# A change to a kernel

A Trainium2 kernel in raw Bass. Each change is traced through the code before it is run; then its result is given, and at the end why.

## The inputs

From the reference program:

~~~python
kernel_name = 'mk_dlrm_tower_d1_rec_r8_55f27a'
~~~

The reference program's inputs, by name, type and shape:

~~~text
r_dense_proj: float32 [2048, 128]
ids: int32 [2048, 26]
tbl_0: float32 [1000, 128]
tbl_1: float32 [1000, 128]
tbl_2: float32 [12500, 128]
tbl_3: float32 [1000, 128]
tbl_4: float32 [1250, 128]
tbl_5: float32 [125000, 128]
tbl_6: float32 [1250, 128]
tbl_7: float32 [12500, 128]
tbl_8: float32 [1000, 128]
tbl_9: float32 [1250, 128]
tbl_10: float32 [12500, 128]
tbl_11: float32 [1000, 128]
tbl_12: float32 [12500, 128]
tbl_13: float32 [1000, 128]
tbl_14: float32 [1250, 128]
tbl_15: float32 [1000, 128]
tbl_16: float32 [1250, 128]
tbl_17: float32 [12500, 128]
tbl_18: float32 [1000, 128]
tbl_19: float32 [12500, 128]
tbl_20: float32 [1000, 128]
tbl_21: float32 [1250, 128]
tbl_22: float32 [12500, 128]
tbl_23: float32 [1250, 128]
tbl_24: float32 [1000, 128]
tbl_25: float32 [1000, 128]
W_top1: float32 [607, 512]
b_top1: float32 [512]
W_top2: float32 [512, 256]
b_top2: float32 [256]
W_top3: float32 [256, 1]
~~~

## The kernel

This version passes the check below.

~~~python
from contextlib import ExitStack
import numpy as np
import concourse.bass as bass
from concourse import mybir
F32 = mybir.dt.float32
F32R = mybir.dt.float32r
I32 = mybir.dt.int32
ACT = mybir.ActivationFunctionType
ALU = mybir.AluOpType
P = 128
D = 128
TABLES = 26
VECS = TABLES + 1
LOOKUPS = 8
LOOK_ROWS = 1000
LOOK_K = 125
LOOK_CH = LOOK_ROWS // LOOK_K
UNIT_CH = LOOK_CH // 2
SLOTS = 4
GATHERS = TABLES - LOOKUPS
ROWS = 1 + GATHERS
ROW = 28
HALF = ROW // 2
FOLD = HALF - 1
QUAD = 32
PAIRS = VECS * (VECS - 1) // 2
CHUNKS = 3
CHUNK = PAIRS // CHUNKS
GROUP = 4
GROUPS = -(-ROWS // GROUP)
DVE_GROUPS = (2,)
ACT_GROUPS = (0, 1, 3, 4)
PARTS = LOOKUPS - 1
GRAM_PARTS = tuple(QUAD * n // PARTS for n in range(PARTS + 1))
H1, H2 = 512, 256
def pair_rows(fields):
    vector = [0] + [1 + f for f in fields]
    rows = []
    for i in range(FOLD):
        for p in range(VECS):
            a, b = (p, i + HALF) if p < i + HALF else (i, p - FOLD)
            a, b = sorted((vector[a], vector[b]))
            rows.append(a * VECS - a * (a + 1) // 2 + b - a - 1)
    return np.array(rows)
def build(nc, dense, ids, look_ids, tables, look_tables, w1_dense, w1_pairs, b1, w2, b2, w3,
          fold_mask, identity, row_numbers, out):
    batch = dense.shape[0]
    tiles = batch // P
    pairs = tiles // 2
    assert tiles % 2 == 0 and pairs >= 3 and len(tables) == GATHERS and GROUPS == 5
    PAIR = 2 * P
    with ExitStack() as ctx:
        def sb(name, shape, dt=F32):
            return ctx.enter_context(nc.sbuf_tensor(name, shape, dt))
        def psum(name, shape):
            return ctx.enter_context(nc.psum_tensor(name, shape, F32))
        def sem(name):
            return ctx.enter_context(nc.semaphore(name))
        ids_sb = [sb(f"ids{j}", [P, GATHERS], I32) for j in range(2)]
        vecs = [sb(f"vecs{j}", [P, ROWS, D]) for j in range(2)]
        vecs_T = [sb(f"vecs_T{j}", [D, P, ROW]) for j in range(2)]
        raw = [sb(f"raw{k}", [P, LOOK_CH * D]) for k in range(2)]
        look_hi = sb("look_hi", [LOOK_K, LOOKUPS, LOOK_CH, D], F32R)
        look_lo = sb("look_lo", [LOOK_K, LOOKUPS, LOOK_CH, D], F32R)
        assert LOOKUPS % 2 == 0 and LOOKUPS % SLOTS == 0
        STEP_IDS = LOOKUPS // 2
        step_ids = [sb(f"step_ids{a}", [P, STEP_IDS, PAIR], I32) for a in range(2)]
        onehot = sb("onehot", [LOOK_K, SLOTS, UNIT_CH, PAIR], F32R)
        looked = sb("looked", [D, LOOKUPS, PAIR])
        row_no = sb("row_no", [P, LOOK_CH])
        gram_rows = sb("gram_rows", [P, 2, FOLD, QUAD])
        pair_rows_sb = sb("pair_rows_sb", [P, PAIRS])
        dense_hi, dense_lo = sb("dense_hi", [D, PAIR], F32R), sb("dense_lo", [D, PAIR], F32R)
        pairs_hi, pairs_lo = sb("pairs_hi", [P, CHUNKS, PAIR], F32R), sb("pairs_lo", [P, CHUNKS, PAIR], F32R)
        h1_hi, h1_lo = sb("h1_hi", [P, H1 // P, PAIR], F32R), sb("h1_lo", [P, H1 // P, PAIR], F32R)
        h2_T = sb("h2_T", [P, H2 // P, PAIR])
        y_row = sb("y_row", [1, PAIR])
        w1_hi, w1_lo = sb("w1_hi", [P, 1 + CHUNKS, H1], F32R), sb("w1_lo", [P, 1 + CHUNKS, H1], F32R)
        w2_hi, w2_lo = sb("w2_hi", [P, H1 // P, H2], F32R), sb("w2_lo", [P, H1 // P, H2], F32R)
        b2_sb = sb("b2_sb", [P, H2 // P])
        w3_sb = sb("w3_sb", [P, H2 // P])
        ident = sb("ident", [P, P])
        mask = sb("mask", [P, FOLD, FOLD], I32)
        vec_dve = psum("vec_dve", [P, GROUP, P])
        vec_act = [psum(f"vec_act{j}", [P, GROUP, P]) for j in range(2)]
        gram = psum("gram", [P, QUAD, QUAD])
        small = psum("small", [P, 512])
        hid1 = psum("hid1", [P, 2, PAIR])
        hid1_end = gram[:, 0:QUAD // 2, :].rearrange("p g n -> p (g n)").rearrange("p (c b) -> p c b", c=2)
        look_ps = psum("look_ps", [D, 512])[:, 0:PAIR]
        pairs_ps = small[:, 0:CHUNKS * P].rearrange("p (c b) -> p c b", c=CHUNKS)
        hid2 = small[:, :].rearrange("p (c b) -> p c b", c=H2 // P)
        y_ps = small[0:1, 0:PAIR]
        ids_in = [sem(f"ids_in{j}") for j in range(2)]
        dense_in = [sem(f"dense_in{j}") for j in range(2)]
        gathered = [sem(f"gathered{j}") for j in range(2)]
        step_ids_in = [sem(f"step_ids_in{a}") for a in range(2)]
        raw_in = [sem(f"raw_in{k}") for k in range(2)]
        raw_high, raw_split = sem("raw_high"), sem("raw_split")
        onehot_made, onehot_used, looked_up, merged = sem("onehot_made"), sem("onehot_used"), sem("looked_up"), sem("merged")
        gather_begun, fold_begun = sem("gather_begun"), sem("fold_begun")
        ident_in, weights_in, mask_in, row_no_in = sem("ident_in"), sem("weights_in"), sem("mask_in"), sem("row_no_in")
        dve_set, w1d_summed = sem("dve_set"), sem("w1d_summed")
        turned_dve, turned_act = sem("turned_dve"), sem("turned_act")
        copied_dve, copied_act = sem("copied_dve"), sem("copied_act")
        dense_high, dense_split = sem("dense_high"), sem("dense_split")
        gram_ready, gram_turned = sem("gram_ready"), sem("gram_turned")
        half_copied, folded = sem("half_copied"), sem("folded")
        pairs_ready, pairs_high, pairs_split = sem("pairs_ready"), sem("pairs_high"), sem("pairs_split")
        h1_ready, h1_high, h1_split = sem("h1_ready"), sem("h1_high"), sem("h1_split")
        h2_ready, h2_copied = sem("h2_ready"), sem("h2_copied")
        y_ready, y_copied, y_out = sem("y_ready"), sem("y_copied"), sem("y_out")
        def at(n):
            return bass.ds(n * P, P)
        def two_parts(tile, k):
            return tile[0:k, :].rearrange("p (c n) -> p c n", c=2)
        def item_count(n):
            return 16 * (n // 2 + 1 + (n >= W1_PAIRS2 and n % 2 == W1_PAIRS2 % 2))
        def positive(n):
            return not isinstance(n, int) or n > 0
        W1_DENSE, W1_PAIRS01, W1_PAIRS2, W2 = range(LOOKUPS, LOOKUPS + 4)
        ITEMS = LOOKUPS + 4
        FIRST_TURN = 4
        def units(a):
            return [(i, (a * LOOKUPS + i) // 2, (a * LOOKUPS + i) % 2) for i in range(LOOKUPS)]
        with nc.Block() as block:
            @block.sync
            def _(sp):
                def load(t, j):
                    if positive(t - 1):
                        sp.wait_ge(turned_act, len(ACT_GROUPS) * (t - 1))
                    sp.dma_start(ids_sb[j][:, :], ids[at(t), :]).then_inc(ids_in[j], 16)
                    sp.dma_start(vecs[j][:, 0, :], dense[at(t), :]).then_inc(dense_in[j], 16)
                def load_step(s, a, pair):
                    if positive(s - 1):
                        sp.wait_ge(onehot_made, LOOKUPS * (s - 1))
                    first = a * LOOKUPS // 2
                    src = look_ids[first:first + STEP_IDS, bass.ds(pair * PAIR, PAIR)]
                    sp.dma_start(step_ids[a][:, :, :],
                                 src.unsqueeze(0).broadcast_to([P, STEP_IDS, PAIR])).then_inc(step_ids_in[a], 16)
                def load_raw(n):
                    if n >= 2:
                        sp.wait_ge(raw_split, n - 1)
                    if n < LOOKUPS:
                        dst, src = raw[n % 2][0:LOOK_K, :], look_tables[n].rearrange("(p c) d -> p (c d)", c=LOOK_CH)
                    elif n == W1_DENSE:
                        dst, src = two_parts(raw[n % 2], D), w1_dense.rearrange("(c k) n -> k c n", k=D)
                    elif n == W1_PAIRS01:
                        dst, src = two_parts(raw[n % 2], CHUNK), w1_pairs[0:2 * CHUNK, :].rearrange("(c k) n -> k c n", k=CHUNK)
                    elif n == W1_PAIRS2:
                        dst, src = raw[n % 2][0:CHUNK, 0:H1], w1_pairs[2 * CHUNK:3 * CHUNK, :]
                    else:
                        dst = raw[n % 2][:, :].rearrange("p (c n) -> p c n", c=H1 // P)
                        src = w2.rearrange("(c k) n -> k c n", k=P)
                    sp.dma_start(dst, src).then_inc(raw_in[n % 2], 16)
                load(0, 0)
                load_raw(0)
                sp.dma_start(row_no[:, :], row_numbers).then_inc(row_no_in, 16)
                load_step(0, 0, 0)
                load_raw(1)
                load_step(1, 1, 0)
                load(1, 1)
                sp.dma_start(ident[:, :], identity).then_inc(ident_in, 16)
                for n in range(2, LOOKUPS):
                    load_raw(n)
                load_step(2, 0, 1)
                sp.dma_start(mask[:, :, :].rearrange("p i q -> p (i q)"), fold_mask).then_inc(mask_in, 16)
                sp.dma_start(b2_sb[:, :], b2).then_inc(weights_in, 16)
                sp.dma_start(w3_sb[:, :], w3).then_inc(weights_in, 16)
                load_raw(W1_DENSE)
                load_raw(W1_PAIRS01)
                load_step(3, 1, 1)
                load(2, 0)
                load_raw(W1_PAIRS2)
                sp.dma_start(raw[W1_PAIRS2 % 2][CHUNK:CHUNK + 1, 0:H1], b1).then_inc(raw_in[W1_PAIRS2 % 2], 16)
                load(3, 1)
                load_raw(W2)
                with sp.Fori(2, pairs) as r:
                    load_step(2 * r, 0, r)
                    load_step(2 * r + 1, 1, r)
                    load(2 * r, 0)
                    load(2 * r + 1, 1)
                sp.wait_ge(y_out, 16 * pairs)
            @block.gpsimd
            def _(pool):
                def gather(t, j, n):
                    if positive(t - 1):
                        pool.wait_ge(turned_act, len(ACT_GROUPS) * (t - 1))
                    pool.wait_ge(ids_in[j], 16 * n)
                    pool.sem_inc(gather_begun, 1)
                    for k in range(GATHERS):
                        nc.gpsimd.indirect_dma_start(
                            out=vecs[j][:, 1 + k, :], out_offset=None, in_=tables[k],
                            in_offset=bass.IndirectOffsetOnAxis(ap=ids_sb[j][:, k:k + 1], axis=0),
                        ).then_inc(gathered[j], 16)
                gather(0, 0, 1)
                gather(1, 1, 1)
                with pool.Fori(1, pairs) as r:
                    gather(2 * r, 0, r + 1)
                    gather(2 * r + 1, 1, r + 1)
            @block.tensor
            def _(pe):
                def turn_group(t, j, q):
                    if q in DVE_GROUPS:
                        n = len(DVE_GROUPS) * t + DVE_GROUPS.index(q)
                        bank, ready, copied, free = vec_dve, turned_dve, copied_dve, n
                    else:
                        k = ACT_GROUPS.index(q)
                        n = len(ACT_GROUPS) * t + k
                        bank, ready, copied, free = vec_act[k % 2], turned_act, copied_act, n - 1
                    if positive(free):
                        pe.wait_ge(copied, free)
                    for v in range(q * GROUP, min(ROWS, (q + 1) * GROUP)):
                        last = nc.tensor.transpose(bank[:, v - q * GROUP, :], vecs[j][:, v, :], ident[:, :])
                    last.then_inc(ready, 1)
                def look_up(s, a, pair, i):
                    _, f, half = units(a)[i]
                    if isinstance(pair, int) and pair == 0 and half == 0:
                        pe.wait_ge(raw_split, f + 1)
                    pe.wait_ge(onehot_made, LOOKUPS * s + i + 1)
                    if half == 0 and positive(LOOKUPS * pair + f):
                        pe.wait_ge(looked_up, LOOKUPS * pair + f)
                    for c in range(UNIT_CH):
                        ch = half * UNIT_CH + c
                        nc.tensor.matmul(look_ps, look_hi[:, f, ch, :], onehot[:, i % SLOTS, c, :],
                                         start=ch == 0, stop=False)
                        last = nc.tensor.matmul(look_ps, look_lo[:, f, ch, :], onehot[:, i % SLOTS, c, :],
                                                start=False, stop=ch == LOOK_CH - 1)
                    last.then_inc(onehot_used, 1)
                def pairs_out(t, after=None):
                    pe.wait_ge(folded, t + 1)
                    if positive(t):
                        pe.wait_ge(pairs_split, t)
                    if after is not None:
                        pe.wait_ge(y_copied, after)
                    for c in range(CHUNKS):
                        last = nc.tensor.transpose(
                            pairs_ps[0:CHUNK, c, :],
                            pair_rows_sb[:, c * CHUNK:(c + 1) * CHUNK], ident[:, :])
                    last.then_inc(pairs_ready, 1)
                def split_product(psum_out, operands):
                    for n, (w_hi, w_lo, x_hi, x_lo, k, k_lo) in enumerate(operands):
                        nc.tensor.matmul(psum_out, w_lo[0:k], x_hi[0:k], start=n == 0, stop=False)
                        nc.tensor.matmul(psum_out, w_hi[0:k_lo], x_lo[0:k_lo], start=False, stop=False)
                        last = nc.tensor.matmul(psum_out, w_hi[0:k], x_hi[0:k],
                                                start=False, stop=n == len(operands) - 1)
                    return last
                def layer1(m, half, psum_out=hid1):
                    if half == 0:
                        pe.wait_ge(pairs_split, 2 * m + 2)
                        pe.wait_ge(dense_split, 2 * m + 2)
                    if psum_out is hid1 and positive(2 * m + half):
                        pe.wait_ge(h1_split, 2 * m + half)
                    for o in range(2):
                        cols = slice((2 * half + o) * P, (2 * half + o + 1) * P)
                        operands = [(w1_hi[:, 0, cols], w1_lo[:, 0, cols], dense_hi[:, :], dense_lo[:, :], D, D)]
                        for c in range(CHUNKS):
                            k = CHUNK + (c == CHUNKS - 1)
                            operands.append((w1_hi[:, 1 + c, cols], w1_lo[:, 1 + c, cols],
                                             pairs_hi[:, c, :], pairs_lo[:, c, :], k, CHUNK))
                        last = split_product(psum_out[:, o, :], operands)
                    last.then_inc(h1_ready, 1)
                def layer2(m, t):
                    pe.wait_ge(h1_split, 2 * m + 2)
                    pe.wait_ge(pairs_split, t)
                    for o in range(H2 // P):
                        cols = slice(o * P, (o + 1) * P)
                        last = split_product(hid2[:, o, :], [
                            (w2_hi[:, c, cols], w2_lo[:, c, cols], h1_hi[:, c, :], h1_lo[:, c, :], P, P)
                            for c in range(H1 // P)])
                    last.then_inc(h2_ready, 1)
                def layer3(m):
                    pe.wait_ge(h2_copied, m + 1)
                    for c in range(H2 // P):
                        last = nc.tensor.matmul(y_ps, w3_sb[:, c:c + 1], h2_T[:, c, :],
                                                start=c == 0, stop=c == H2 // P - 1)
                    last.then_inc(y_ready, 1)
                def gram_part(j, part):
                    for g in range(GRAM_PARTS[part], GRAM_PARTS[part + 1]):
                        for s in range(P // QUAD):
                            v = vecs_T[j][:, s * QUAD + g, :]
                            last = nc.tensor.matmul(
                                gram[s * QUAD:s * QUAD + VECS, g, 0:2 * FOLD], v[:, 0:VECS],
                                v.rearrange("d (h n) -> d h n", h=2)[:, :, 0:FOLD], start=True, stop=True)
                    return last
                def turn_rows(t, j, pair):
                    pe.wait_ge(dense_in[j], 16 * (pair + 1))
                    pe.wait_ge(gathered[j], 16 * GATHERS * (pair + 1))
                    for q in range(GROUPS):
                        turn_group(t, j, q)
                def wait_for_vecs(t):
                    pe.wait_ge(copied_dve, len(DVE_GROUPS) * (t + 1))
                    pe.wait_ge(copied_act, len(ACT_GROUPS) * (t + 1))
                    pe.wait_ge(merged, t + 1)
                    if positive(t):
                        pe.wait_ge(gram_turned, t)
                def tile(t, j, pair, first=False, mlp=True, look=True):
                    def unit(i):
                        if look:
                            look_up(t + 2, j, pair + 1, i)
                    if not first:
                        turn_rows(t, j, pair)
                        pairs_out(t - 1, after=pair - 1 if j == 0 and positive(pair - 1) else None)
                    unit(0)
                    if mlp and j == 0:
                        layer1(pair - 1, 0)
                    if mlp and j == 1:
                        layer2(pair - 1, t)
                    unit(1)
                    wait_for_vecs(t)
                    gram_part(j, 0)
                    if mlp and j == 0:
                        layer1(pair - 1, 1)
                    if mlp and j == 1:
                        layer3(pair - 1)
                    for part in range(1, PARTS):
                        unit(part + 1)
                        last = gram_part(j, part)
                    last.then_inc(gram_ready, 1)
                pe.wait_ge(ident_in, 16)
                pe.wait_ge(dve_set, 3)
                for i in range(LOOKUPS):
                    look_up(0, 0, 0, i)
                for i in range(LOOKUPS):
                    if i == FIRST_TURN:
                        turn_rows(0, 0, 0)
                    look_up(1, 1, 0, i)
                tile(0, 0, 0, first=True, mlp=False)
                tile(1, 1, 0, mlp=False)
                pe.wait_ge(raw_split, ITEMS)
                pe.wait_ge(weights_in, 2 * 16)
                with pe.Fori(1, pairs - 1) as r:
                    tile(2 * r, 0, r)
                    tile(2 * r + 1, 1, r)
                tile(tiles - 2, 0, pairs - 1, look=False)
                last = tiles - 1
                pairs_out(last - 1)
                layer2(pairs - 2, last)
                layer3(pairs - 2)
                turn_rows(last, 1, pairs - 1)
                wait_for_vecs(last)
                for part in range(PARTS):
                    end = gram_part(1, part)
                end.then_inc(gram_ready, 1)
                pairs_out(last, after=pairs - 1)
                layer1(pairs - 1, 0)
                pe.wait_ge(gram_turned, tiles)
                layer1(pairs - 1, 1, hid1_end)
                layer2(pairs - 1, tiles)
                layer3(pairs - 1)
            def copy_group(engine_copy, bank, j, q):
                lo, hi = q * GROUP, min(ROWS, (q + 1) * GROUP)
                return engine_copy(vecs_T[j][:, :, lo:hi].rearrange("d b v -> d v b"), bank[:, 0:hi - lo, :])
            @block.vector
            def _(dve):
                def turn(t):
                    dve.wait_ge(gram_ready, t + 1)
                    nc.vector.transpose(gram_rows[:, :, :, :].rearrange("p h n m -> p (h n m)"),
                                        gram[:, :, 0:2 * FOLD].rearrange("p g n -> p n g")).then_inc(gram_turned, 1)
                    block_ip = pair_rows_sb[:, :].rearrange("p (i m) -> p i m", i=FOLD)
                    dve.wait_ge(gram_turned, t + 1)
                    if positive(t):
                        dve.wait_ge(pairs_ready, t)
                    nc.vector.tensor_copy(block_ip, gram_rows[:, 1, :, 0:VECS]).then_inc(half_copied, 1)
                    dve.wait_ge(half_copied, t + 1)
                    dve.sem_inc(fold_begun, 1)
                    nc.vector.copy_predicated(block_ip[:, :, HALF:VECS], mask[:, :, :],
                                              gram_rows[:, 0, :, 1:HALF]).then_inc(folded, 1)
                def copy(t, j, k):
                    dve.wait_ge(turned_dve, len(DVE_GROUPS) * t + k + 1)
                    copy_group(nc.vector.tensor_copy, vec_dve, j, DVE_GROUPS[k]).then_inc(copied_dve, 1)
                def make_unit(s, a, i, f, half):
                    if positive(LOOKUPS * s + i + 1 - SLOTS):
                        dve.wait_ge(onehot_used, LOOKUPS * s + i + 1 - SLOTS)
                    for c in range(UNIT_CH):
                        ch = half * UNIT_CH + c
                        last = nc.vector.tensor_scalar(
                            onehot[:, i % SLOTS, c, :], step_ids[a][0:LOOK_K, f - a * LOOKUPS // 2, :],
                            row_no[0:LOOK_K, ch:ch + 1], None, ALU.is_equal)
                    last.then_inc(onehot_made, 1)
                def take_low(n, lo, hi, source):
                    dve.wait_ge(raw_high, n + 1)
                    return nc.vector.tensor_tensor(lo, source, hi.bitcast(F32), ALU.subtract).then_inc(raw_split, 1)
                def pairs_low(t, j):
                    dve.wait_ge(pairs_high, t + 1)
                    at_t = slice(j * P, (j + 1) * P)
                    nc.vector.tensor_tensor(pairs_lo[0:CHUNK, :, at_t], pairs_ps[0:CHUNK, :, :],
                                            pairs_hi[0:CHUNK, :, at_t].bitcast(F32), ALU.subtract).then_inc(pairs_split, 1)
                def dense_low(t, j):
                    dve.wait_ge(dense_high, t + 1)
                    at_t = slice(j * P, (j + 1) * P)
                    nc.vector.tensor_tensor(dense_lo[:, at_t], vecs_T[j][:, :, 0],
                                            dense_hi[:, at_t].bitcast(F32), ALU.subtract).then_inc(dense_split, 1)
                def h1_low(m, half, psum_in=hid1):
                    dve.wait_ge(h1_high, 2 * m + half + 1)
                    outs = slice(2 * half, 2 * half + 2)
                    nc.vector.scalar_tensor_tensor(out=h1_lo[:, outs, :], in0=psum_in[:, :, :], scalar=0.0,
                                                   in1=h1_hi[:, outs, :].bitcast(F32), op0=ALU.max,
                                                   op1=ALU.subtract).then_inc(h1_split, 1)
                def tile(t, j, pair, first=False, mlp=True, look=True):
                    made = units(j)
                    def unit(i):
                        if look:
                            make_unit(t + 2, j, *made[i])
                    if look:
                        dve.wait_ge(step_ids_in[j], 16 * (pair + 2))
                    unit(0)
                    unit(1)
                    if not first:
                        turn(t - 1)
                        copy(t, j, 0)
                        pairs_low(t - 1, 1 - j)
                    unit(2)
                    if j == 1:
                        dense_low(t - 1, 0)
                        dense_low(t, 1)
                    if mlp and j == 0:
                        h1_low(pair - 1, 0)
                    unit(3)
                    unit(4)
                    if mlp and j == 0:
                        h1_low(pair - 1, 1)
                    for i in range(5, LOOKUPS):
                        unit(i)
                nc.vector.memset(gram[:, 0:16, :], 0.0).then_inc(dve_set, 1)
                nc.vector.memset(gram[:, 16:32, :], 0.0).then_inc(dve_set, 1)
                nc.vector.memset(pairs_hi[96:P, CHUNKS - 1, :].bitcast(F32), 1.0).then_inc(dve_set, 1)
                dve.wait_ge(row_no_in, 16)
                for s in range(2):
                    dve.wait_ge(step_ids_in[s], 16)
                    for i, f, half in units(s):
                        if s == 1 and i == FIRST_TURN + 2:
                            copy(0, 0, 0)
                        make_unit(s, s, i, f, half)
                        if half == 0:
                            take_low(f, look_lo[:, f, :, :].rearrange("p c d -> p (c d)"),
                                     look_hi[:, f, :, :].rearrange("p c d -> p (c d)"), raw[f % 2][0:LOOK_K, :])
                tile(0, 0, 0, first=True, mlp=False)
                dve.wait_ge(mask_in, 16)
                both = raw[W1_DENSE % 2]
                dve.wait_ge(raw_in[W1_DENSE % 2], item_count(W1_DENSE))
                nc.vector.tensor_tensor(both[:, 0:H1], both[:, 0:H1], both[:, H1:2 * H1], ALU.add).then_inc(w1d_summed, 1)
                take_low(W1_DENSE, w1_lo[:, 0, :], w1_hi[:, 0, :], both[:, 0:H1])
                take_low(W1_PAIRS01, w1_lo[0:CHUNK, 1:3, :], w1_hi[0:CHUNK, 1:3, :],
                         two_parts(raw[W1_PAIRS01 % 2], CHUNK))
                tile(1, 1, 0, mlp=False)
                take_low(W1_PAIRS2, w1_lo[0:CHUNK + 1, 3, :], w1_hi[0:CHUNK + 1, 3, :],
                         raw[W1_PAIRS2 % 2][0:CHUNK + 1, 0:H1])
                take_low(W2, w2_lo[:, :, :].rearrange("p c n -> p (c n)"),
                         w2_hi[:, :, :].rearrange("p c n -> p (c n)"), raw[W2 % 2][:, :])
                with dve.Fori(1, pairs - 1) as r:
                    tile(2 * r, 0, r)
                    tile(2 * r + 1, 1, r)
                tile(tiles - 2, 0, pairs - 1, look=False)
                last = tiles - 1
                turn(last - 1)
                pairs_low(last - 1, 0)
                copy(last, 1, 0)
                dense_low(last - 1, 0)
                dense_low(last, 1)
                turn(last)
                pairs_low(last, 1)
                h1_low(pairs - 1, 0)
                h1_low(pairs - 1, 1, hid1_end)
            @block.scalar
            def _(act):
                def copy(t, j, k):
                    bank = vec_act[k % 2]
                    act.wait_ge(turned_act, len(ACT_GROUPS) * t + k + 1)
                    if k == 0 and positive(t - 1):
                        act.wait_ge(dense_split, t - 1)
                    copy_group(nc.scalar.copy, bank, j, ACT_GROUPS[k]).then_inc(copied_act, 1)
                def dense_to_high(t, j, copied):
                    act.wait_ge(copied_act, copied)
                    nc.scalar.copy(dense_hi[:, j * P:(j + 1) * P], vecs_T[j][:, :, 0]).then_inc(dense_high, 1)
                def pairs_to_high(t, j):
                    act.wait_ge(pairs_ready, t + 1)
                    nc.scalar.copy(pairs_hi[0:CHUNK, :, j * P:(j + 1) * P], pairs_ps[0:CHUNK, :, :]
                                   ).then_inc(pairs_high, 1)
                def relu1(m, half, psum_in=hid1):
                    act.wait_ge(h1_ready, 2 * m + half + 1)
                    nc.scalar.activation(h1_hi[:, 2 * half:2 * half + 2, :], psum_in[:, :, :], ACT.Relu).then_inc(h1_high, 1)
                def relu2(m):
                    act.wait_ge(h2_ready, m + 1)
                    nc.scalar.activation(h2_T[:, 0, :], hid2[:, 0, :], ACT.Relu, bias=b2_sb[:, 0:1])
                    nc.scalar.activation(h2_T[:, 1, :], hid2[:, 1, :], ACT.Relu,
                                         bias=b2_sb[:, 1:2]).then_inc(h2_copied, 1)
                def result(m):
                    act.wait_ge(y_ready, m + 1)
                    if positive(m):
                        act.wait_ge(y_out, 16 * m)
                    nc.scalar.copy(y_row[0:1, :], y_ps).then_inc(y_copied, 1)
                    act.wait_ge(y_copied, m + 1)
                    act.dma_start(out[0:1, bass.ds(m * PAIR, PAIR)], y_row[0:1, :]).then_inc(y_out, 16)
                def take_looked(s, a, pair, i):
                    _, f, half = units(a)[i]
                    if half == 1:
                        if f == 0 and positive(pair):
                            act.wait_ge(merged, 2 * pair)
                        act.wait_ge(onehot_used, LOOKUPS * s + i + 1)
                        nc.scalar.copy(looked[:, f, :], look_ps).then_inc(looked_up, 1)
                def merge(t, j, pair):
                    act.wait_ge(looked_up, LOOKUPS * (pair + 1))
                    nc.scalar.copy(vecs_T[j][:, :, ROWS:VECS].rearrange("d b v -> d v b"),
                                   looked[:, :, j * P:(j + 1) * P]).then_inc(merged, 1)
                def copies(t, j):
                    for k in range(len(ACT_GROUPS)):
                        copy(t, j, k)
                def merge_pair(pair):
                    merge(2 * pair, 0, pair)
                    merge(2 * pair + 1, 1, pair)
                def dense_pair(pair):
                    dense_to_high(2 * pair, 0, len(ACT_GROUPS) * 2 * pair + 1)
                    dense_to_high(2 * pair + 1, 1, len(ACT_GROUPS) * (2 * pair + 1) + 1)
                def tile(t, j, pair, first=False, mlp=True, look=True):
                    def unit(i):
                        if look:
                            take_looked(t + 2, j, pair + 1, i)
                    if not first:
                        copies(t, j)
                        pairs_to_high(t - 1, 1 - j)
                    unit(0)
                    if j == 0:
                        merge_pair(pair)
                        if mlp:
                            relu1(pair - 1, 0)
                    else:
                        dense_pair(pair)
                        if mlp:
                            relu2(pair - 1)
                    unit(1)
                    if mlp and j == 0:
                        relu1(pair - 1, 1)
                    if mlp and j == 1:
                        result(pair - 1)
                    for i in range(2, LOOKUPS):
                        unit(i)
                def take_high(n, hi, source):
                    act.wait_ge(raw_in[n % 2], item_count(n))
                    nc.scalar.copy(hi, source).then_inc(raw_high, 1)
                def table_to_high(k):
                    take_high(k, look_hi[:, k, :, :].rearrange("p c d -> p (c d)"), raw[k % 2][0:LOOK_K, :])
                ahead = LOOKUPS // 2
                for k in range(ahead):
                    table_to_high(k)
                for s in range(2):
                    for i, f, half in units(s):
                        if s == 1 and i == FIRST_TURN:
                            copies(0, 0)
                        take_looked(s, s, 0, i)
                        if half == 1 and f + ahead < LOOKUPS:
                            table_to_high(f + ahead)
                tile(0, 0, 0, first=True, mlp=False)
                act.wait_ge(w1d_summed, 1)
                take_high(W1_DENSE, w1_hi[:, 0, :], raw[W1_DENSE % 2][:, 0:H1])
                take_high(W1_PAIRS01, w1_hi[0:CHUNK, 1:3, :], two_parts(raw[W1_PAIRS01 % 2], CHUNK))
                act.wait_ge(dve_set, 3)
                act.wait_ge(weights_in, 2 * 16)
                tile(1, 1, 0, mlp=False)
                take_high(W1_PAIRS2, w1_hi[0:CHUNK + 1, 3, :], raw[W1_PAIRS2 % 2][0:CHUNK + 1, 0:H1])
                take_high(W2, w2_hi[:, :, :].rearrange("p c n -> p (c n)"), raw[W2 % 2][:, :])
                with act.Fori(1, pairs - 1) as r:
                    tile(2 * r, 0, r)
                    tile(2 * r + 1, 1, r)
                tile(tiles - 2, 0, pairs - 1, look=False)
                last = tiles - 1
                pairs_to_high(last - 1, 0)
                relu2(pairs - 2)
                result(pairs - 2)
                copies(last, 1)
                dense_pair(pairs - 1)
                pairs_to_high(last, 1)
                relu1(pairs - 1, 0)
                relu1(pairs - 1, 1, hid1_end)
                relu2(pairs - 1)
                result(pairs - 1)
def kernel(**inputs):
    import concourse.bacc as bacc
    from concourse.bass_utils import run_bass_kernel_spmd
    nc = bacc.Bacc("TRN2", target_bir_lowering=False, num_devices=1)
    w1 = np.asarray(inputs["W_top1"])
    dense = np.ascontiguousarray(inputs["r_dense_proj"])
    ids = np.asarray(inputs["ids"])
    small = [f for f in range(TABLES) if inputs[f"tbl_{f}"].shape[0] == LOOK_ROWS][:LOOKUPS]
    large = [f for f in range(TABLES) if f not in small]
    arrays = {
        "dense": dense,
        "ids": np.ascontiguousarray(ids[:, large]),
        "look_ids": np.ascontiguousarray(ids[:, small].T),
        "w1_dense": np.ascontiguousarray(np.concatenate([w1[0:D], w1[D + PAIRS:]], axis=0)),
        "w1_pairs": np.ascontiguousarray(w1[D:D + PAIRS][pair_rows(large + small)]),
        "b1": np.ascontiguousarray(np.asarray(inputs["b_top1"]).reshape(1, H1)),
        "w2": np.ascontiguousarray(inputs["W_top2"]),
        "b2": np.ascontiguousarray(np.asarray(inputs["b_top2"]).reshape(H2 // P, P).T),
        "w3": np.ascontiguousarray(np.asarray(inputs["W_top3"]).reshape(H2 // P, P).T),
        "fold_mask": np.ascontiguousarray(np.broadcast_to(
            np.triu(np.ones((FOLD, FOLD), np.int32)).reshape(1, -1), (P, FOLD * FOLD))),
        "identity": np.eye(P, dtype=np.float32),
        "row_numbers": np.arange(P * LOOK_CH, dtype=np.float32).reshape(P, LOOK_CH),
    }
    for f in range(TABLES):
        arrays[f"tbl_{f}"] = np.ascontiguousarray(inputs[f"tbl_{f}"])
    ap = {name: nc.dram_tensor(name, a.shape, mybir.dt.from_np(a.dtype), kind="ExternalInput").ap()
          for name, a in arrays.items()}
    out = nc.dram_tensor("y", (1, dense.shape[0]), F32, kind="ExternalOutput").ap()
    build(nc, ap["dense"], ap["ids"], ap["look_ids"], [ap[f"tbl_{f}"] for f in large],
          [ap[f"tbl_{f}"] for f in small], ap["w1_dense"], ap["w1_pairs"], ap["b1"], ap["w2"], ap["b2"],
          ap["w3"], ap["fold_mask"], ap["identity"], ap["row_numbers"], out)
    r = run_bass_kernel_spmd(nc, [arrays], core_ids=[0])
    return r.results[0]["y"].reshape(dense.shape[0], 1)
~~~

## The check

Each version is built for the chip and then run in the instruction-level simulator with its race detector on. The run must end, and the outputs must be finite and agree with the reference within bounds. A version can fail by a data race, a semaphore race, a deadlock, NaN or inf, wrong values, a read of memory that it has not written, or a refusal by the build. The simulator fills memory that was never written with NaN and refuses most reads of bytes that still belong to an earlier tile.

## Change 1, to the kernel above

~~~diff
--- before.py
+++ after.py
@@ -16,6 +16,7 @@
 LOOK_K = 125
 LOOK_CH = LOOK_ROWS // LOOK_K
 UNIT_CH = LOOK_CH // 2
+RAWS = 4
 SLOTS = 4
 GATHERS = TABLES - LOOKUPS
 ROWS = 1 + GATHERS
@@ -30,7 +31,7 @@
 GROUPS = -(-ROWS // GROUP)
 DVE_GROUPS = (2,)
 ACT_GROUPS = (0, 1, 3, 4)
-PARTS = LOOKUPS - 1
+PARTS = LOOKUPS // 2
 GRAM_PARTS = tuple(QUAD * n // PARTS for n in range(PARTS + 1))
 H1, H2 = 512, 256
 def pair_rows(fields):
@@ -59,7 +60,7 @@
         ids_sb = [sb(f"ids{j}", [P, GATHERS], I32) for j in range(2)]
         vecs = [sb(f"vecs{j}", [P, ROWS, D]) for j in range(2)]
         vecs_T = [sb(f"vecs_T{j}", [D, P, ROW]) for j in range(2)]
-        raw = [sb(f"raw{k}", [P, LOOK_CH * D]) for k in range(2)]
+        raw = [sb(f"raw{k}", [P, LOOK_CH * D]) for k in range(RAWS)]
         look_hi = sb("look_hi", [LOOK_K, LOOKUPS, LOOK_CH, D], F32R)
         look_lo = sb("look_lo", [LOOK_K, LOOKUPS, LOOK_CH, D], F32R)
         assert LOOKUPS % 2 == 0 and LOOKUPS % SLOTS == 0
@@ -91,12 +92,25 @@
         pairs_ps = small[:, 0:CHUNKS * P].rearrange("p (c b) -> p c b", c=CHUNKS)
         hid2 = small[:, :].rearrange("p (c b) -> p c b", c=H2 // P)
         y_ps = small[0:1, 0:PAIR]
+        W1_DENSE, W1_PAIRS01, W1_PAIRS2, W2 = range(LOOKUPS, LOOKUPS + 4)
+        ITEMS = LOOKUPS + 4
+        def parts(n):
+            if n < LOOKUPS:
+                return look_hi[:, n, :, :], look_lo[:, n, :, :]
+            return {W1_DENSE: (w1_hi[:, 0:1, :], w1_lo[:, 0:1, :]),
+                    W1_PAIRS01: (w1_hi[0:CHUNK, 1:3, :], w1_lo[0:CHUNK, 1:3, :]),
+                    W1_PAIRS2: (w1_hi[0:CHUNK + 1, 3:4, :], w1_lo[0:CHUNK + 1, 3:4, :]),
+                    W2: (w2_hi[:, :, :], w2_lo[:, :, :])}[n]
+        def raw_as(n, k, chunks, width):
+            return raw[n % RAWS][0:k, 0:chunks * width].rearrange("p (c n) -> p c n", c=chunks)
+        def raw_part(n):
+            return raw_as(n, *parts(n)[0].shape)
         ids_in = [sem(f"ids_in{j}") for j in range(2)]
         dense_in = [sem(f"dense_in{j}") for j in range(2)]
         gathered = [sem(f"gathered{j}") for j in range(2)]
         step_ids_in = [sem(f"step_ids_in{a}") for a in range(2)]
-        raw_in = [sem(f"raw_in{k}") for k in range(2)]
-        raw_high, raw_split = sem("raw_high"), sem("raw_split")
+        item_in = [sem(f"item_in{n}") for n in range(ITEMS)]
+        item_high, item_split = sem("item_high"), sem("item_split")
         onehot_made, onehot_used, looked_up, merged = sem("onehot_made"), sem("onehot_used"), sem("looked_up"), sem("merged")
         gather_begun, fold_begun = sem("gather_begun"), sem("fold_begun")
         ident_in, weights_in, mask_in, row_no_in = sem("ident_in"), sem("weights_in"), sem("mask_in"), sem("row_no_in")
@@ -112,24 +126,21 @@
         y_ready, y_copied, y_out = sem("y_ready"), sem("y_copied"), sem("y_out")
         def at(n):
             return bass.ds(n * P, P)
-        def two_parts(tile, k):
-            return tile[0:k, :].rearrange("p (c n) -> p c n", c=2)
-        def item_count(n):
-            return 16 * (n // 2 + 1 + (n >= W1_PAIRS2 and n % 2 == W1_PAIRS2 % 2))
         def positive(n):
             return not isinstance(n, int) or n > 0
-        W1_DENSE, W1_PAIRS01, W1_PAIRS2, W2 = range(LOOKUPS, LOOKUPS + 4)
-        ITEMS = LOOKUPS + 4
         FIRST_TURN = 4
         def units(a):
             return [(i, (a * LOOKUPS + i) // 2, (a * LOOKUPS + i) % 2) for i in range(LOOKUPS)]
         with nc.Block() as block:
             @block.sync
             def _(sp):
-                def load(t, j):
+                def load_ids(t, j, n):
+                    if positive(n):
+                        sp.wait_ge(gathered[j], 16 * GATHERS * n)
+                    sp.dma_start(ids_sb[j][:, :], ids[at(t), :]).then_inc(ids_in[j], 16)
+                def load_dense(t, j):
                     if positive(t - 1):
                         sp.wait_ge(turned_act, len(ACT_GROUPS) * (t - 1))
-                    sp.dma_start(ids_sb[j][:, :], ids[at(t), :]).then_inc(ids_in[j], 16)
                     sp.dma_start(vecs[j][:, 0, :], dense[at(t), :]).then_inc(dense_in[j], 16)
                 def load_step(s, a, pair):
                     if positive(s - 1):
@@ -138,48 +149,48 @@
                     src = look_ids[first:first + STEP_IDS, bass.ds(pair * PAIR, PAIR)]
                     sp.dma_start(step_ids[a][:, :, :],
                                  src.unsqueeze(0).broadcast_to([P, STEP_IDS, PAIR])).then_inc(step_ids_in[a], 16)
-                def load_raw(n):
-                    if n >= 2:
-                        sp.wait_ge(raw_split, n - 1)
-                    if n < LOOKUPS:
-                        dst, src = raw[n % 2][0:LOOK_K, :], look_tables[n].rearrange("(p c) d -> p (c d)", c=LOOK_CH)
-                    elif n == W1_DENSE:
-                        dst, src = two_parts(raw[n % 2], D), w1_dense.rearrange("(c k) n -> k c n", k=D)
-                    elif n == W1_PAIRS01:
-                        dst, src = two_parts(raw[n % 2], CHUNK), w1_pairs[0:2 * CHUNK, :].rearrange("(c k) n -> k c n", k=CHUNK)
-                    elif n == W1_PAIRS2:
-                        dst, src = raw[n % 2][0:CHUNK, 0:H1], w1_pairs[2 * CHUNK:3 * CHUNK, :]
-                    else:
-                        dst = raw[n % 2][:, :].rearrange("p (c n) -> p c n", c=H1 // P)
-                        src = w2.rearrange("(c k) n -> k c n", k=P)
-                    sp.dma_start(dst, src).then_inc(raw_in[n % 2], 16)
-                load(0, 0)
-                load_raw(0)
+                def load_item(n, dst, src):
+                    if n >= RAWS:
+                        sp.wait_ge(item_split, n - RAWS + 1)
+                    sp.dma_start(dst, src).then_inc(item_in[n], 16)
+                def load_table(f):
+                    load_item(f, raw_part(f), look_tables[f].rearrange("(p c) d -> p c d", c=LOOK_CH))
+                load_ids(0, 0, 0)
                 sp.dma_start(row_no[:, :], row_numbers).then_inc(row_no_in, 16)
                 load_step(0, 0, 0)
-                load_raw(1)
+                load_table(0)
+                load_ids(1, 1, 0)
+                sp.dma_start(ident[:, :], identity).then_inc(ident_in, 16)
+                load_table(1)
+                load_dense(0, 0)
+                load_table(2)
                 load_step(1, 1, 0)
-                load(1, 1)
-                sp.dma_start(ident[:, :], identity).then_inc(ident_in, 16)
-                for n in range(2, LOOKUPS):
-                    load_raw(n)
-                load_step(2, 0, 1)
+                load_dense(1, 1)
+                load_table(3)
                 sp.dma_start(mask[:, :, :].rearrange("p i q -> p (i q)"), fold_mask).then_inc(mask_in, 16)
                 sp.dma_start(b2_sb[:, :], b2).then_inc(weights_in, 16)
                 sp.dma_start(w3_sb[:, :], w3).then_inc(weights_in, 16)
-                load_raw(W1_DENSE)
-                load_raw(W1_PAIRS01)
+                for f in range(4, LOOKUPS):
+                    load_table(f)
+                load_item(W1_DENSE, raw_as(W1_DENSE, D, 2, H1), w1_dense.rearrange("(c k) n -> k c n", k=D))
+                load_ids(2, 0, 1)
+                load_step(2, 0, 1)
+                load_item(W1_PAIRS01, raw_part(W1_PAIRS01),
+                          w1_pairs[0:2 * CHUNK, :].rearrange("(c k) n -> k c n", k=CHUNK))
+                load_dense(2, 0)
+                load_item(W1_PAIRS2, raw_as(W1_PAIRS2, CHUNK, 1, H1)[:, 0, :], w1_pairs[2 * CHUNK:3 * CHUNK, :])
+                load_item(W1_PAIRS2, raw_part(W1_PAIRS2)[CHUNK:CHUNK + 1, 0, :], b1)
+                load_item(W2, raw_part(W2), w2.rearrange("(c k) n -> k c n", k=P))
+                load_ids(3, 1, 1)
                 load_step(3, 1, 1)
-                load(2, 0)
-                load_raw(W1_PAIRS2)
-                sp.dma_start(raw[W1_PAIRS2 % 2][CHUNK:CHUNK + 1, 0:H1], b1).then_inc(raw_in[W1_PAIRS2 % 2], 16)
-                load(3, 1)
-                load_raw(W2)
+                load_dense(3, 1)
                 with sp.Fori(2, pairs) as r:
+                    load_ids(2 * r, 0, r)
                     load_step(2 * r, 0, r)
+                    load_dense(2 * r, 0)
+                    load_ids(2 * r + 1, 1, r)
                     load_step(2 * r + 1, 1, r)
-                    load(2 * r, 0)
-                    load(2 * r + 1, 1)
+                    load_dense(2 * r + 1, 1)
                 sp.wait_ge(y_out, 16 * pairs)
             @block.gpsimd
             def _(pool):
@@ -216,7 +227,7 @@
                 def look_up(s, a, pair, i):
                     _, f, half = units(a)[i]
                     if isinstance(pair, int) and pair == 0 and half == 0:
-                        pe.wait_ge(raw_split, f + 1)
+                        pe.wait_ge(item_split, f + 1)
                     pe.wait_ge(onehot_made, LOOKUPS * s + i + 1)
                     if half == 0 and positive(LOOKUPS * pair + f):
                         pe.wait_ge(looked_up, LOOKUPS * pair + f)
@@ -302,20 +313,24 @@
                         turn_rows(t, j, pair)
                         pairs_out(t - 1, after=pair - 1 if j == 0 and positive(pair - 1) else None)
                     unit(0)
+                    unit(1)
                     if mlp and j == 0:
                         layer1(pair - 1, 0)
                     if mlp and j == 1:
                         layer2(pair - 1, t)
-                    unit(1)
                     wait_for_vecs(t)
                     gram_part(j, 0)
+                    unit(2)
                     if mlp and j == 0:
                         layer1(pair - 1, 1)
                     if mlp and j == 1:
                         layer3(pair - 1)
+                    unit(3)
                     for part in range(1, PARTS):
-                        unit(part + 1)
                         last = gram_part(j, part)
+                        if part < PARTS - 1:
+                            unit(2 * part + 2)
+                            unit(2 * part + 3)
                     last.then_inc(gram_ready, 1)
                 pe.wait_ge(ident_in, 16)
                 pe.wait_ge(dve_set, 3)
@@ -327,7 +342,7 @@
                     look_up(1, 1, 0, i)
                 tile(0, 0, 0, first=True, mlp=False)
                 tile(1, 1, 0, mlp=False)
-                pe.wait_ge(raw_split, ITEMS)
+                pe.wait_ge(item_split, ITEMS)
                 pe.wait_ge(weights_in, 2 * 16)
                 with pe.Fori(1, pairs - 1) as r:
                     tile(2 * r, 0, r)
@@ -378,9 +393,10 @@
                             onehot[:, i % SLOTS, c, :], step_ids[a][0:LOOK_K, f - a * LOOKUPS // 2, :],
                             row_no[0:LOOK_K, ch:ch + 1], None, ALU.is_equal)
                     last.then_inc(onehot_made, 1)
-                def take_low(n, lo, hi, source):
-                    dve.wait_ge(raw_high, n + 1)
-                    return nc.vector.tensor_tensor(lo, source, hi.bitcast(F32), ALU.subtract).then_inc(raw_split, 1)
+                def take_low(n):
+                    dve.wait_ge(item_high, n + 1)
+                    hi, lo = parts(n)
+                    nc.vector.tensor_tensor(lo, raw_part(n), hi.bitcast(F32), ALU.subtract).then_inc(item_split, 1)
                 def pairs_low(t, j):
                     dve.wait_ge(pairs_high, t + 1)
                     at_t = slice(j * P, (j + 1) * P)
@@ -433,21 +449,17 @@
                             copy(0, 0, 0)
                         make_unit(s, s, i, f, half)
                         if half == 0:
-                            take_low(f, look_lo[:, f, :, :].rearrange("p c d -> p (c d)"),
-                                     look_hi[:, f, :, :].rearrange("p c d -> p (c d)"), raw[f % 2][0:LOOK_K, :])
+                            take_low(f)
+                dve.wait_ge(item_in[W1_DENSE], 16)
+                both = raw_as(W1_DENSE, D, 2, H1)
+                nc.vector.tensor_tensor(both[:, 0, :], both[:, 0, :], both[:, 1, :], ALU.add).then_inc(w1d_summed, 1)
                 tile(0, 0, 0, first=True, mlp=False)
                 dve.wait_ge(mask_in, 16)
-                both = raw[W1_DENSE % 2]
-                dve.wait_ge(raw_in[W1_DENSE % 2], item_count(W1_DENSE))
-                nc.vector.tensor_tensor(both[:, 0:H1], both[:, 0:H1], both[:, H1:2 * H1], ALU.add).then_inc(w1d_summed, 1)
-                take_low(W1_DENSE, w1_lo[:, 0, :], w1_hi[:, 0, :], both[:, 0:H1])
-                take_low(W1_PAIRS01, w1_lo[0:CHUNK, 1:3, :], w1_hi[0:CHUNK, 1:3, :],
-                         two_parts(raw[W1_PAIRS01 % 2], CHUNK))
+                take_low(W1_DENSE)
+                take_low(W1_PAIRS01)
                 tile(1, 1, 0, mlp=False)
-                take_low(W1_PAIRS2, w1_lo[0:CHUNK + 1, 3, :], w1_hi[0:CHUNK + 1, 3, :],
-                         raw[W1_PAIRS2 % 2][0:CHUNK + 1, 0:H1])
-                take_low(W2, w2_lo[:, :, :].rearrange("p c n -> p (c n)"),
-                         w2_hi[:, :, :].rearrange("p c n -> p (c n)"), raw[W2 % 2][:, :])
+                take_low(W1_PAIRS2)
+                take_low(W2)
                 with dve.Fori(1, pairs - 1) as r:
                     tile(2 * r, 0, r)
                     tile(2 * r + 1, 1, r)
@@ -520,6 +532,7 @@
                         copies(t, j)
                         pairs_to_high(t - 1, 1 - j)
                     unit(0)
+                    unit(1)
                     if j == 0:
                         merge_pair(pair)
                         if mlp:
@@ -528,37 +541,35 @@
                         dense_pair(pair)
                         if mlp:
                             relu2(pair - 1)
-                    unit(1)
+                    unit(2)
                     if mlp and j == 0:
                         relu1(pair - 1, 1)
                     if mlp and j == 1:
                         result(pair - 1)
-                    for i in range(2, LOOKUPS):
+                    for i in range(3, LOOKUPS):
                         unit(i)
-                def take_high(n, hi, source):
-                    act.wait_ge(raw_in[n % 2], item_count(n))
-                    nc.scalar.copy(hi, source).then_inc(raw_high, 1)
-                def table_to_high(k):
-                    take_high(k, look_hi[:, k, :, :].rearrange("p c d -> p (c d)"), raw[k % 2][0:LOOK_K, :])
+                def take_high(n):
+                    act.wait_ge(item_in[n], 16 * (2 if n == W1_PAIRS2 else 1))
+                    nc.scalar.copy(parts(n)[0], raw_part(n)).then_inc(item_high, 1)
                 ahead = LOOKUPS // 2
                 for k in range(ahead):
-                    table_to_high(k)
+                    take_high(k)
                 for s in range(2):
                     for i, f, half in units(s):
                         if s == 1 and i == FIRST_TURN:
                             copies(0, 0)
                         take_looked(s, s, 0, i)
                         if half == 1 and f + ahead < LOOKUPS:
-                            table_to_high(f + ahead)
+                            take_high(f + ahead)
                 tile(0, 0, 0, first=True, mlp=False)
                 act.wait_ge(w1d_summed, 1)
-                take_high(W1_DENSE, w1_hi[:, 0, :], raw[W1_DENSE % 2][:, 0:H1])
-                take_high(W1_PAIRS01, w1_hi[0:CHUNK, 1:3, :], two_parts(raw[W1_PAIRS01 % 2], CHUNK))
+                take_high(W1_DENSE)
+                take_high(W1_PAIRS01)
                 act.wait_ge(dve_set, 3)
                 act.wait_ge(weights_in, 2 * 16)
                 tile(1, 1, 0, mlp=False)
-                take_high(W1_PAIRS2, w1_hi[0:CHUNK + 1, 3, :], raw[W1_PAIRS2 % 2][0:CHUNK + 1, 0:H1])
-                take_high(W2, w2_hi[:, :, :].rearrange("p c n -> p (c n)"), raw[W2 % 2][:, :])
+                take_high(W1_PAIRS2)
+                take_high(W2)
                 with act.Fori(1, pairs - 1) as r:
                     tile(2 * r, 0, r)
                     tile(2 * r + 1, 1, r)
~~~

### Trace

1. The hunks in order.
 - `RAWS = 4`; `PARTS` goes from 7 to 4, so `GRAM_PARTS` becomes (0, 8, 16, 24, 32).
 - `raw` grows from two to four buffers of 4 KiB per partition.
 - New helpers `parts`, `raw_as` and `raw_part`; one `item_in[n]` per item replaces `raw_in`; `item_high` and `item_split` replace `raw_high` and `raw_split`.
 - SP: `load` splits into `load_ids` (waits on `gathered`) and `load_dense`; `load_item` is added and the issue order changes.
 - PE: `look_up` and the pre-loop wait use `item_split`; `tile` moves `unit(1)` earlier and issues units two per gram part.
 - DVE: `take_low(n)` uses `parts`; the W1 sum moves ahead of `tile(0, ...)`.
 - ACT: `tile` moves `unit(1)` ahead of `merge_pair`/`dense_pair` and `unit(2)` ahead of `relu1`/`result`; `take_high(n)` uses `parts`.

2. SBUF space in bytes per partition, since `raw` adds 8192. ids 144, vecs 19456, vecs_T 28672, raw 16384, look 65536, step_ids 8192, onehot 16384, looked 8192, row_no 32, gram_rows 3328, pair_rows 1404, dense 2048, pairs 6144, h1 8192, h2_T 2048, y_row 1024, w1 16384, w2 8192, b2 and w3 16, ident 512, mask 676. The sum is 212960. The Trainium skill's SBUF page gives about 208 KiB usable, which is 212992. The named tensors fit by 32 bytes; any padding or built-in constants of the allocator are not printed, so this stays a small open risk.

3. Does the gram split cover every column group? Parts are [0,8), [8,16), [16,24) and [24,32). `gram_part(j, 0)` and parts 1 to 3 run once each. Units on PE are 0, 1, then 2, 3, then 4, 5 after part 1 and 6, 7 after part 2: eight in order. Covered.

4. Do the new views match? A table gives `parts` shape (125, 8, 128), and `raw_part` takes 1024 columns. `W1_PAIRS01` gives (117, 2, 512), `W1_PAIRS2` (118, 1, 512), `W2` (128, 4, 256). `raw_as(W1_DENSE, D, 2, H1)` covers both halves of `raw[0]`, and the sum lands in its first 512 columns, which is what `raw_part(W1_DENSE)` reads. The bias row goes to partition 117 of `raw[2]`, and `take_high` waits 32 for that item's two DMAs, the full count that the DMA page requires. All bytes have a writer first.

5. Can the four-slot ring overwrite a live buffer? `sp.wait_ge(item_split, n - RAWS + 1)`: n=4 waits 1 (item 0 split), n=8 waits 5 (item 4), n=11 waits 8 (item 7). `take_low` itself waits `item_high` at n+1, so ACT's read is finished too. Both counters advance in item order on a single engine each. The ring holds.

6. Is reloading ids after `gathered` sound? `load_ids(2, 0, 1)` waits 16 * 18 = 288 on `gathered[0]`, meaning all eighteen gathers of tile 0 have completed. The next group cannot raise that semaphore before `ids_in[0]` reaches 32, which comes from this very load. In the loop, r=2 waits 576, and tile 2's gathers make that up. Ids are not overwritten while a gather still reads them.

7. Does startup advance? ACT takes items 0 to 3 with no wait besides `item_in`. DVE makes unit 0 and splits item 0, which lets SP load item 4, and PE look up table 0. ACT's `take_high(4)` follows f=0; item 4 needs only split 1. The last, `take_high(7)`, needs split 4, which DVE reaches in step 0. `item_in[W1_DENSE]` needs split 5, reached in step 1 before the moved sum. Startup reaches `tile(0, ...)` on DVE, PE and ACT.

8. ACT's `tile(0, 0, 0, first=True, mlp=False)` with `look` true: the order is now `unit(0)`, `unit(1)`, then `if j == 0: merge_pair(pair)`. `unit(i)` calls `take_looked(t + 2, j, pair + 1, i)`, here `take_looked(2, 0, 1, i)`. `units(0)[0]` is (0, 0, 0): half 0, so nothing is done. `units(0)[1]` is (1, 0, 1): f=0, half=1.

9. What does that unit wait for? `if f == 0 and positive(pair): act.wait_ge(merged, 2 * pair)` with pair=1, so `merged` must reach 2. That wait protects `looked[:, 0, :]` until the earlier pair is merged. Who increments `merged`? Only `merge`, through `.then_inc(merged, 1)`, called only from `merge_pair`, which only ACT's `tile` with j == 0 calls. No earlier `merge_pair` exists: the prologue's ACT code does `take_high`, `take_looked` and `copies` only. The value is therefore 0 at the wait.

10. Can anything else raise it? The two merges for pair 0 come after this wait in the same ACT stream, and ACT cannot pass the wait to issue them. Before the change, `unit(1)` stood after `merge_pair(pair)`, so `merged` could reach 2 first. Now ACT waits on its own later instructions. The same pattern recurs for each pair but the last, whose tile has `look=False`: `pair + 1` demands 2 * (pair + 1) while only 2 * pair merges can have been issued.

11. The consequence on the other engines: PE runs `unit(0)` and `unit(1)` of tile 0, then `wait_for_vecs(0)` asks for `merged` at least 1 and stalls. DVE makes a few more one-hot units, then stops on `onehot_used` or on `gram_ready` in `turn(0)`. SP ends at `load_dense(3, 1)`, which needs `turned_act` 8 from tile 1. Nothing releases ACT.

12. The j=1 half of the move is harmless alone: `units(1)[1]` has f=4, so the `merged` wait does not apply, and `dense_pair` depends only on `copied_act`. The `unit(2)` move is half 0 and does nothing on ACT.

13. Weighing: the ring, views and ids reload hold. The ACT self-wait on `merged` is certain on every schedule and arises at the first tile, before any output. The only thing that could come earlier is an allocation refusal from the 32-byte margin, which the printed lines do not establish. The forecast is a hang.

Verdict before the run: it deadlocks (chance of passing: 2 in 100).

### Result

The version was refused by the build.

~~~text
AssertionError: ran out of SBUF while allocating tensor mask (dt.int32[128, 13, 13]); need 676B, have 448B (base=228896, top=229344)
  line 617, in kernel: build(nc, ap["dense"], ap["ids"], ap["look_ids"], [ap[f"tbl_{f}"] for f in large],
  line 84, in build: mask = sb("mask", [P, FOLD, FOLD], I32)
  line 55, in sb: return ctx.enter_context(nc.sbuf_tensor(name, shape, dt))
~~~

## Trying a fix

The message refuses `mask`: 676 bytes needed, 448 left between base 228896 and top 229344, so 228 short. Step 2 counts 212960 bytes, hence 212284 before `mask`; the base lies 16612 higher, likely reserved space and padding. `RAWS = 4` added 8192 bytes and used the room up. A repair must free at least 228 bytes while keeping four buffers. `y_row` takes 1024 and is first written by `result(0)`, after `y_ready`; PE reaches that only past `pe.wait_ge(item_split, ITEMS)`, when every use of `raw` has ended. It can therefore live in `raw[0]`. Behind the refusal stands the ACT self-wait of steps 8 to 10, a second fault: `unit(1)` must follow `merge_pair(pair)`, yet can stay before `relu1` and `dense_pair`.

~~~diff
--- before.py
+++ after.py
@@ -76,5 +76,5 @@
         h1_hi, h1_lo = sb("h1_hi", [P, H1 // P, PAIR], F32R), sb("h1_lo", [P, H1 // P, PAIR], F32R)
         h2_T = sb("h2_T", [P, H2 // P, PAIR])
-        y_row = sb("y_row", [1, PAIR])
+        y_row = raw[0][0:1, 0:PAIR]
         w1_hi, w1_lo = sb("w1_hi", [P, 1 + CHUNKS, H1], F32R), sb("w1_lo", [P, 1 + CHUNKS, H1], F32R)
         w2_hi, w2_lo = sb("w2_hi", [P, H1 // P, H2], F32R), sb("w2_lo", [P, H1 // P, H2], F32R)
@@ -533,7 +533,8 @@
                         pairs_to_high(t - 1, 1 - j)
                     unit(0)
+                    if j == 0:
+                        merge_pair(pair)
                     unit(1)
                     if j == 0:
-                        merge_pair(pair)
                         if mlp:
                             relu1(pair - 1, 0)
~~~

Dropping 1024 bytes puts the base before `mask` near 227872, leaving about 1472 for its 676. The alias is ordered: `item_split` at 12 covers all reads of `raw[0]`, and `y_ready` carries that to ACT. With both merges issued first, `merged` reaches 2 * (pair + 1) before `unit(1)` waits, and PE's two units need no later ACT work. The remaining risk is a third fault in the reordered startup or ids loads; a pass is likely. Chance of passing: 88 in 100.

The patched version passed the check.

The pass bears out both edits together; the patched version was not run on a chip. It cures the refusal and keeps all four `raw` buffers, since the alias only reuses bytes whose reads the `item_split` wait has ended. It gives up the place of `unit(1)` ahead of `merge_pair(pair)` on ACT. No run had the alias without the `unit(1)` edit, so the need for the `unit(1)` edit rests on the code.

## Why change 1 failed

The rule that decides, which the message itself applies: each tensor must fit between the allocator's base and its top, and the base counts bytes beside the printed shapes, here 16612 of them, likely reserved space and padding. Before the change two `raw` buffers left 8192 bytes more, so the last tensor fitted. The `unit(1)` hunks have no part in this refusal.

On a chip. The build refuses this version, so no program exists and nothing reaches a chip.

The trace in hindsight. Step 2 went wrong. Its sum is correct, but "The named tensors fit by 32 bytes" treats "about 208 KiB" as exact and leaves padding as "a small open risk". Rounding up to 32 bytes, which is inferred, would add 100 before `mask` (48 for the two `ids_sb`, 4 for `pair_rows_sb`, 48 for `b2_sb` and `w3_sb`) and break that margin. Step 13 then forecast a hang, although a refusal by the build comes before any run.

Steps 8 to 10 describe a second fault that the code supports but no run showed, because the build stopped first. The patched version lacks it.

Step 11 is loose about DVE. With `onehot_used` at 18, `unit(6)` of `tile(0, 0, 0)` needs 16 + 6 + 1 - 4 = 19, so DVE would stop there and not reach `turn(0)`.

To carry over. When a change adds buffers to a nearly full SBUF, allow for padding of the tensors and for reserved bytes; a margin of 32 bytes against an approximate limit is no evidence that the kernel fits.
